# A change to a kernel

A Trainium2 kernel in raw Bass. Each change is traced through the code before it is run; then its result is given, and at the end why.

## The inputs

From the reference program:

~~~python
kernel_name = 'mk_decoder_preln_d1_seqx_r8_98e28b'
~~~

The reference program's inputs, by name, type and shape:

~~~text
x: float32 [64, 128, 128]
ctx_1024: float32 [64, 77, 128]
L0_attn_Wqkv: float32 [128, 384]
L0_attn_Wo: float32 [128, 128]
L0_attn_bo: float32 [128]
L0_xattn_Wq: float32 [128, 128]
L0_xattn_bq: float32 [128]
L0_xattn_Wk: float32 [128, 128]
L0_xattn_bk: float32 [128]
L0_xattn_Wv: float32 [128, 128]
L0_xattn_bv: float32 [128]
L0_xattn_Wo: float32 [128, 128]
L0_xattn_bo: float32 [128]
L0_xattn_w1: float32 [64, 3]
L0_xattn_b1: float32 [64]
L0_xattn_w2: float32 [64, 64]
L0_xattn_b2: float32 [64]
L0_xattn_w3: float32 [1, 64]
L0_xattn_b3: float32 [1]
L0_ffn_gate_w: float32 [8, 128]
L0_ffn_w_gate: float32 [512, 128]
L0_ffn_w_up: float32 [512, 128]
L0_ffn_w_down: float32 [128, 512]
L0_ffn_A1: float32 [8, 16, 128]
L0_ffn_B1: float32 [8, 512, 16]
L0_ffn_A3: float32 [8, 16, 128]
L0_ffn_B3: float32 [8, 512, 16]
L0_ffn_A2: float32 [8, 16, 512]
L0_ffn_B2: float32 [8, 128, 16]
~~~

## The kernel

This version passes the check below. Parts that the changes do not touch are left out, as marked.

~~~python
import math
import concourse.bass as bass
from concourse import mybir
from contextlib import ExitStack
F32 = mybir.dt.float32
F32R = mybir.dt.float32r
BF16 = mybir.dt.bfloat16
F16 = mybir.dt.float16
ACT = mybir.ActivationFunctionType
ALU = mybir.AluOpType
AX = mybir.AxisListType
B, T, C, H, DK = 64, 128, 128, 16, 8
# ... lines 13 to 17 left out
def need(eng, sem, value):
    if isinstance(value, int) and value <= 0:
        return
    eng.wait_ge(sem, value)
# ... lines 22 to 91 left out
def self_attention(nc, X, ST, MEAN, RSTD, ln, constants, dram, load_later, load_context):
# ... lines 93 to 95 left out
    with ctx:
# ... lines 97 to 102 left out
        SQ, SK, M, O, R, L = ps("SQ", 1024), ps("SK", 1024), ps("M", 512), ps("O", 512), ps("R", 512), ps("L", 512)
# ... lines 104 to 153 left out
        max_ready = sem("max_ready")
# ... lines 155 to 165 left out
        onT_sb = sem("onT_sb")
        proj_ps = sem("proj_ps")
        x_done = sem("x_done")
        def real(b):
            return not isinstance(b, int) or 0 <= b < B
# ... lines 171 to 246 left out
        def _(act):
# ... lines 248 to 276 left out
            def onT_copy(b):
                act.wait_ge(onT_ps, b + 1)
                need(act, proj_ps, b)
                nc.scalar.copy(onT[:], R[:, 0:T]).then_inc(onT_sb, 1)
# ... lines 281 to 315 left out
        def _(dve):
# ... lines 317 to 336 left out
            def row_max(b, h, p):
                dve.wait_ge(sq_ps, 2 * b + h + 1)
                need(dve, mT_ps, b - 1)
                nc.vector.tensor_reduce(mx[:, p, 2 * JH * h:2 * JH * h + 2 * JH],
                                        SQ[:].rearrange("q (j k) -> q j k", k=T), AX.X, ALU.max).then_inc(max_ready, 1)
            def norm(b):
                dve.wait_ge(oT_ps, b + 1)
                sums = R[:, 0:2 * T].rearrange("q (u x) -> q u x", x=32)[:, :, 0:2 * DK + 2]
# ... lines 345 to 412 left out
        def _(pe):
            mm, tr = nc.tensor.matmul, nc.tensor.transpose
# ... lines 415 to 421 left out
            def qkv(b):
                pe.wait_ge(xnT_sb, b + 1)
                mm(M[:, 0:3 * C], xnT[:], wqkv[:], start=True, stop=True).then_inc(qkv_ps, 1)
# ... lines 425 to 429 left out
            def product(pair, a, h, k, weights, moving, stop):
                rows = slice(64 * h + 32 * a, 64 * h + 32 * a + 32)
                return mm(bank(pair, a), weights[rows, k], moving[rows].rearrange("c j t -> c (j t)"),
                          start=False, stop=stop)
            def both_scores(b, h, k, i, now, then):
                after, hs, ks = b + h + 1, 1 - h, (k + h + 1) % RING
                queries, keys = HQK[:, :, 0:T], HQK[:, :, T:2 * T]
                if then:
                    need(pe, max_ready, 2 * after + hs)
                    for a in range(2):
                        mm(bank(SQ, a), identb[:], causal[:], start=True, stop=False)
                if now:
# ... lines 442 to 446 left out
                    for a in range(2):
                        g = 2 * h + a
                        mm(bank(SK, a), pick_row[:], shift[:, k % 2, JH * g:JH * g + JH, :].rearrange("c j t -> c (j t)"),
# ... lines 450 to 465 left out
            def max_transpose(b, p):
                pe.wait_ge(max_ready, 2 * b + 2)
                need(pe, x_done, b - 3)
                tr(L[0:H, 0:T], mx[:, p, :], ident[:]).then_inc(mT_ps, 1)
            def pv(b, h, k):
# ... lines 471 to 474 left out
                for e in range(2):
                    for t in range(4):
                        head = 2 * t + e
                        at = 256 * e + 32 * (4 * h + t)
                        last = mm(O[32 * t:32 * t + 32, h * T:h * T + T], VA[:, k].rearrange("k e x -> k (e x)")[:, at:at + 32],
# ... lines 480 to 482 left out
            def o_transpose(b):
                pe.wait_ge(o_sb, b + 1)
                need(pe, onT_sb, b)
                for h in range(2):
                    last = tr(R[:, h * T:(h + 1) * T], o[:, h * T:(h + 1) * T], ident[:])
                last.then_inc(oT_ps, 1)
            def on_transpose(b):
                pe.wait_ge(o_norm, b + 1)
                tr(R[:, 0:T], on[:], ident[:]).then_inc(onT_ps, 1)
            def project(b):
                pe.wait_ge(onT_sb, b + 1)
                need(pe, x_done, b)
                pe.wait_ge(mT_sb, b + 4 if not isinstance(b, int) else min(b + 4, B))
                mm(L[:, T:T + C], onT[:], wo[:], start=True, stop=True).then_inc(proj_ps, 1)
            pe.wait_ge(first_loaded, 32)
            def step(n, k, i):
# ... lines 499 to 513 left out
                if real(n + 1):
                    max_transpose(n + 1, (k + 1) % 2)
# ... lines 516 to 523 left out
def cross_attention(nc, X, ST, MEAN, RSTD, ln, constants, loaded, context, ffn, dram):
    GROUP = 4
    RINGS = 3
    SLOTS = RINGS * GROUP
    ROUNDS = B // GROUP
    LAG = GROUP + 3
# ... lines 530 to 534 left out
    HIDDEN = slice(3 * T, 3 * T + GROUP * H)
    ORDER = CROSS_ORDER
    ctx = ExitStack()
    with ctx:
# ... lines 539 to 544 left out
        SQ, SK, M, O, R = ps("SQ", 1536), ps("SK", 1024), ps("M", 512), ps("O", 512), ps("R", 512)
# ... lines 546 to 551 left out
        w1s = sb("w1s", [128, 3, 64])
        w2p = sb("w2p", [64, 128])
        w3r = sb("w3r", [64, 128])
# ... lines 555 to 580 left out
        qk = sb("qk", [C, GROUP])
        FEAT = sb("FEAT", [128, 3, SLOTS * H])
        h1 = sb("h1", [64, GROUP * H])
        h2 = sb("h2", [64, GROUP * H])
        lt = sb("lt", [128, GROUP * H])
        CF = sb("CF", [128, GROUP * H])
        cfs = lt
        cfd = sb("cfd", [H, GROUP * H])
# ... lines 589 to 618 left out
        prepared = sem("prepared")
# ... lines 620 to 633 left out
        max_ready = sem("max_ready")
# ... lines 635 to 643 left out
        sim_ready = sem("sim_ready")
        zv_ready = sem("zv_ready")
        var_ready = sem("var_ready")
        mlp_ps = sem("mlp_ps")
        mlp_act = sem("mlp_act")
# ... lines 649 to 665 left out
        onT_sb = sem("onT_sb")
# ... lines 667 to 670 left out
        PREPARED = 7
        def real(b):
            return 0 <= b < B
        def mlp_round(n):
            r = (n - GROUP - 1) // GROUP
            return r if (n - GROUP - 1) % GROUP == 0 and 0 <= r < ROUNDS else None
# ... lines 677 to 679 left out
        def of_group(tile, r):
            p = r % RINGS
            return tile[:, p * GROUP * H:(p + 1) * GROUP * H]
# ... lines 683 to 711 left out
        def _(pool):
# ... lines 713 to 730 left out
            def similarity(r):
                part = slice(r % RINGS * GROUP, r % RINGS * GROUP + GROUP)
                pool.wait_ge(k_sb, GROUP * (r + 1))
                need(pool, mlp_ps, 3 * (r - RINGS) + 1)
                nc.gpsimd.tensor_tensor(qk[:], qsum[:, part], ksum[:, part], ALU.mult).then_inc(qk_ready, 1)
                pool.wait_ge(qk_ready, r + 1)
                nc.gpsimd.tensor_tensor(of_group(FEAT[:, 0], r).rearrange("c (s h) -> c s h", h=H),
                                        headsel[:].unsqueeze(1).to_broadcast([C, GROUP, H]),
                                        qk[:].unsqueeze(2).to_broadcast([C, GROUP, H]), ALU.mult).then_inc(sim_ready, 1)
            def variance(i):
                cols = slice(slot(2 * i) * H, slot(2 * i) * H + 2 * H)
                need(pool, mlp_ps, 3 * (2 * i // GROUP - RINGS) + 1)
# ... lines 743 to 746 left out
                nc.gpsimd.tensor_tensor(FEAT[:, 2, cols], zv[:], zr[:, i % 2], ALU.mult).then_inc(var_ready, 1)
# ... lines 748 to 753 left out
            def key_masks(b):
                need(pool, sq_ps, b - 1)
                for part, (tile, keys) in enumerate(((KMH, HK), (KML, LK))):
                    if part == 1:
# ... lines 758 to 766 left out
            for n in STEPS:
                if n % 2 == 1 and real(n - 2):
                    variance((n - 3) // 2)
                if mlp_round(n + 1) is not None:
# ... lines 771 to 775 left out
                if real(n + 2):
                    low(n + 2)
                    key_masks(n + 2)
                if n + 6 < SLOTS:
                    fill(n + 6)
                if 1 <= n <= 4:
                    nc.gpsimd.memset(P[:, n - 1], 0.0).then_inc(p_set, 1)
        @block.scalar
        def _(act):
            def xcT_copy(b):
                act.wait_ge(xcT_ps, b + 1)
                need(act, qkv_ps, b)
                nc.scalar.copy(xcT[:], M[:, 512 - T - TC:512]).then_inc(xcT_sb, 1)
            def qkv_copy(b):
                s = slot(b)
                act.wait_ge(qkv_ps, b + 1)
                need(act, qbl_ready, b - SLOTS + 1)
                need(act, sim_ready, b // GROUP - RINGS + 1)
                nc.scalar.activation(QK[:, s, 0:T], M[:, 0:T], ACT.Identity, bias=bq[:],
                                     accum_out=qsum[:, s:s + 1]).then_inc(q_sb, 1)
                nc.scalar.activation(QK[:, s, T:T + TC], M[:, T:T + TC], ACT.Identity, bias=bk[:],
                                     accum_out=ksum[:, s:s + 1]).then_inc(k_sb, 1)
                if b < VRING:
                    act.wait_ge(va_set, 2 * b + 2)
                need(act, pv_ps, 2 * (b - VRING) + 2)
                v = M[0:TC, T + TC:2 * T + TC].rearrange("k (u e d) -> k e u d", e=2, d=DK)
                units = VA[0:TC, b % VRING, :, 0:32 * (H // 2)].rearrange("k e (u x) -> k e u x", x=32)
                nc.scalar.copy(units[:, :, :, 0:DK], v).then_inc(v_sb, 1)
            def mT_copy(b):
                act.wait_ge(mT_ps, b + 1)
                if b < SLOTS:
                    act.wait_ge(mT_set, b + 1)
                nc.scalar.activation(mT[0:H, slot(b)], O[0:H, 2 * T:3 * T], ACT.Copy, scale=-1.0).then_inc(mT_sb, 1)
            def exp_e(b):
                act.wait_ge(neg_ps, b + 1)
                need(act, z1_done, b - 1)
                need(act, e2_ready, b - 1)
                two = SQ[:, 0:1024].rearrange("q (n x) -> q n x", n=2)[:, :, 0:6 * TC]
                nc.scalar.activation(E1[:, b % 2, 0:12 * TC].rearrange("q (n x) -> q n x", n=2), two, ACT.Exp, scale=1.0 / R8)
                nc.scalar.activation(E1[:, b % 2, 12 * TC:16 * TC], SQ[:, 1024:1024 + 4 * TC], ACT.Exp,
                                     scale=1.0 / R8).then_inc(e1_ready, 1)
            def scaled(b):
                s = slot(b)
                act.wait_ge(cf_ready, 2 * (b // GROUP) + 2)
                need(act, qm_ready, 2 * b - 2)
                need(act, qbl_ready, b - 1)
                nc.scalar.activation(QBH[:, b % 2], QK[:, s, 0:T], ACT.Copy, scale=cfc[:, s:s + 1]).then_inc(qbh_ready, 1)
                if b > 0:
                    act.wait_ge(m_row[(b - 1) % 2], 64 * ((b - 1) // 2 + 1))
                nc.scalar.activation(row[:], mT[0:H, s].bitcast(F32), ACT.Copy, scale=cfh[:, s:s + 1]).then_inc(row_sb, 1)
            def exps(b, h):
                act.wait_ge(sk_ps, 2 * b + h + 1)
                need(act, pv_ps, 2 * b + h - 3)
                if b < 2:
                    act.wait_ge(p_set, 4)
                nc.scalar.activation(P[0:TC, (2 * b + h) % 4, :], SK[0:TC, :], ACT.Exp).then_inc(p_ready, 1)
            def o_copy(b):
                act.wait_ge(pv_ps, 2 * b + 2)
                need(act, oT_ps, b)
                nc.scalar.copy(o[:], O[:, 0:2 * T]).then_inc(o_sb, 1)
            def onT_copy(b):
                act.wait_ge(onT_ps, b + 1)
                need(act, proj_ps, b)
                nc.scalar.copy(onT[:], R[:, 2 * T:3 * T]).then_inc(onT_sb, 1)
            def gelu1(r):
                act.wait_ge(mlp_ps, 3 * r + 1)
                nc.scalar.activation(h1[:], R[0:64, HIDDEN], ACT.Gelu, bias=b1s[:]).then_inc(mlp_act, 1)
            def gelu2(r):
                act.wait_ge(mlp_ps, 3 * r + 2)
                nc.scalar.activation(h2[:], R[0:64, HIDDEN], ACT.Gelu, bias=b2[:]).then_inc(mlp_act, 1)
            def inverse_t(r):
                act.wait_ge(bounded, r + 1)
                need(act, cf_ready, 2 * r)
                nc.scalar.activation(CF[:], lt[:], ACT.Exp, scale=-1.0).then_inc(mlp_act, 1)
            def weight_high(i):
                name, scale = list(FFN_WEIGHTS)[i], list(FFN_WEIGHTS.values())[i][2]
                act.wait_ge(weights_loaded, 16 * len(FFN_WEIGHTS))
                nc.scalar.activation(hi[name][:], raw[name], ACT.Copy, scale=scale).then_inc(high, 1)
            act.wait_ge(loaded, ALL_LOADED)
            act.wait_ge(ffn_loaded, 16 * len(FFN_CONSTANTS))
            rows4 = ident[:].rearrange("k (g r) -> k g r", r=32)[:, :, 0:1]
            for n in STEPS:
                r = mlp_round(n)
                if real(n - LAG):
                    exps(n - LAG, 0)
                if real(n - LAG + 1):
                    scaled(n - LAG + 1)
                if real(n + 2):
                    xcT_copy(n + 2)
                if r is not None:
                    gelu1(r)
                if real(n - LAG - 1):
                    o_copy(n - LAG - 1)
                if r is not None:
                    gelu2(r)
                if real(n):
                    mT_copy(n)
                if real(n + 2):
                    qkv_copy(n + 2)
                if real(n - LAG):
                    exps(n - LAG, 1)
                if r is not None:
                    inverse_t(r)
                if real(n - LAG - 1):
                    onT_copy(n - LAG - 1)
                if real(n):
                    exp_e(n)
                if 0 <= n - B - 2 < len(FFN_WEIGHTS):
                    weight_high(n - B - 2)
                if n == B + LAG - 1:
                    ln.root(act, 5, 0, 56)
                if n == -2:
                    ln.root(act, 4, 48, B)
                    nc.scalar.copy(heads[:].rearrange("h (g k) -> h g k", k=TC),
                                   ident[:, 0:H].unsqueeze(2).to_broadcast([128, H, TC])).then_inc(heads_set, 1)
                if n == 1:
                    nc.scalar.copy(pick[:], rows4.to_broadcast([128, QUADS, T])).then_inc(pick_set, 1)
                    act.wait_ge(bias_ps, 1)
                    nc.scalar.copy(bias_high[:], R[0:2, 0:C]).then_inc(bias_sb, 1)
        @block.vector
        def _(dve):
            dve.wait_ge(loaded, ALL_LOADED)
            dve.wait_ge(ffn_loaded, 16 * len(FFN_CONSTANTS))
            def weight_low(i):
                name, scale = list(FFN_WEIGHTS)[i], list(FFN_WEIGHTS.values())[i][2]
                dve.wait_ge(high, i + 1)
                nc.vector.scalar_tensor_tensor(lo[name][:], raw[name], scale, hi[name][:].bitcast(F32),
                                               ALU.mult, ALU.subtract).then_inc(low_done, 1)
            def prepare():
                for f, scale in enumerate((1.0 / (T * TC * R8), 1.0 / (T * R8), 1.0 / (T * (TC - 1)))):
                    nc.vector.tensor_scalar(w1s[:, f, :], w1b[:, f, :], scale, None, ALU.mult).then_inc(prepared, 1)
                nc.vector.memset(w2p[:, 64:128], 0.0).then_inc(prepared, 1)
                nc.vector.tensor_copy(w2p[:, 0:64], w2[:]).then_inc(prepared, 1)
                nc.vector.tensor_copy(w3r[:], w3[:].to_broadcast([64, 128])).then_inc(prepared, 1)
                nc.vector.scalar_tensor_tensor(b1s[:], w1c[:], -1.0 / (TC * (TC - 1)), b1[:], ALU.mult,
                                               ALU.add).then_inc(prepared, 1)
            def split_bias():
                dve.wait_ge(bias_sb, 1)
                nc.vector.scalar_tensor_tensor(bias[:], bias_high[:].bitcast(F32), ident[0:2, 1:2], R[0:2, 0:C], ALU.mult,
                                               ALU.subtract).then_inc(prepared, 1)
            def layernorm(b):
                need(dve, xcT_ps, b - 1)
                nc.vector.tensor_scalar(xn[:, b % 2, :], X[:, b * C:b * C + C], MEAN[:, b:b + 1], RSTD[:, b:b + 1],
                                        ALU.subtract, ALU.mult).then_inc(xn_ready, 1)
            def cast(b):
                dve.wait_ge(q_sb, b + 1)
                dve.wait_ge(k_sb, b + 1)
                need(dve, sk_ps, 2 * (b - SLOTS) + 2)
                nc.vector.tensor_copy(HK[:, slot(b), 0:TC], QK[:, slot(b), T:T + TC]).then_inc(h_ready, 1)
                need(dve, sq_ps, b - QRING + 1)
                nc.vector.tensor_copy(HQ[:, b % QRING], QK[:, slot(b), 0:T]).then_inc(h_ready, 1)
            def row_max(b):
                dve.wait_ge(sq_ps, b + 1)
                need(dve, mlp_ps, 3 * (b // GROUP - RINGS) + 1)
                m = FEAT[:, 1, columns(b)]
                two = SQ[:, 0:1024].rearrange("q (n x) -> q n x", n=2)[:, :, 0:6 * TC]
                nc.vector.tensor_reduce(m[:, 0:12].rearrange("q (n j) -> q n j", n=2),
                                        two.rearrange("q n (j k) -> q n j k", k=TC), AX.X, ALU.max).then_inc(max_ready, 1)
                nc.vector.tensor_reduce(m[:, 12:16], SQ[:, 1024:1024 + 4 * TC].rearrange("q (j k) -> q j k", k=TC), AX.X,
                                        ALU.max).then_inc(max_ready, 1)
            def sum_e(b):
                dve.wait_ge(e1_ready, b + 1)
                nc.vector.tensor_reduce(ZS[:, 0, columns(b)], E1[:, b % 2].rearrange("q (h k) -> q h k", k=TC), AX.X,
                                        ALU.add).then_inc(z1_done, 1)
            def sum_e2(b):
                dve.wait_ge(e2_ready, b + 1)
                nc.vector.tensor_reduce(ZS[:, 1, columns(b)], E2[:].rearrange("q (h k) -> q h k", k=TC), AX.X,
                                        ALU.add).then_inc(z2_done, 1)
            def bound(r):
                dve.wait_ge(mlp_ps, 3 * r + 3)
                need(dve, mlp_act, 3 * r)
                nc.vector.tensor_scalar(lt[:], R[:, HIDDEN], b3[:], LOG_T_MIN, ALU.add, ALU.max).then_inc(bounded, 1)
            def inverse_sums(i):
                cols = slice(slot(2 * i) * H, slot(2 * i) * H + 2 * H)
                dve.wait_ge(z1_done, 2 * i + 2)
                need(dve, var_ready, i - 1)
                nc.vector.reciprocal(zr[:, i % 2], ZS[:, 0, cols]).then_inc(zr_ready, 1)
            def factors(r):
                part = slice(r % RINGS * GROUP, r % RINGS * GROUP + GROUP)
                dve.wait_ge(mlp_act, 3 * r + 3)
                need(dve, row_sb, GROUP * (r - RINGS + 1))
# ... lines 957 to 959 left out
                nc.vector.scalar_tensor_tensor(by_slot(cfs[:]), by_slot(CF[:]), 0.5,
                                               headsel[:].unsqueeze(1).to_broadcast([C, GROUP, H]), ALU.mult,
                                               ALU.mult).then_inc(cf_step, 1)
                nc.vector.scalar_tensor_tensor(by_slot(cfd[:]), by_slot(CF[0:H]), 0.5,
                                               ident[0:H, 0:H].unsqueeze(1).to_broadcast([H, GROUP, H]), ALU.mult,
                                               ALU.mult).then_inc(cf_step, 1)
                dve.wait_ge(cf_step, 2 * r + 1)
                nc.vector.tensor_reduce(cfc[:, part], by_slot(cfs[:]), AX.X, ALU.add).then_inc(cf_ready, 1)
                dve.wait_ge(cf_step, 2 * r + 2)
                nc.vector.tensor_reduce(cfh[:, part], by_slot(cfd[:]), AX.X, ALU.add).then_inc(cf_ready, 1)
# ... lines 970 to 975 left out
            def norm(b):
                dve.wait_ge(oT_ps, b + 1)
                sums = R[:, 0:2 * T].rearrange("q (u x) -> q u x", x=32)[:, :, 0:2 * DK + 2]
# ... lines 979 to 992 left out
            for n in STEPS:
# ... lines 994 to 1006 left out
                if r is not None:
                    bound(r)
                if real(n - LAG - 1) and r is None:
# ... lines 1010 to 1012 left out
                if r is not None and real(n - LAG - 1):
# ... lines 1014 to 1018 left out
                if r is not None:
                    factors(r)
                if n == -3:
                    ln.variance(dve, 4, 48, B)
                if n == -1:
                    ln.inverse(dve, 4, 48, B)
                if 0 <= n - B - 3 < len(FFN_WEIGHTS):
                    weight_low(n - B - 3)
                if n == B + LAG - 1:
                    dve.wait_ge(rows_done, 56)
                    ln.variance(dve, 5, 0, 56)
                if n == B + LAG:
                    ln.inverse(dve, 5, 0, 56)
                if n == 0:
                    prepare()
                if n == 2:
                    split_bias()
                    nc.vector.memset(HK[:, :, TC:T].bitcast(F32), 0.0).then_inc(pads_set, 1)
                if n == 3:
                    nc.vector.memset(LK[:, :, TC:T].bitcast(F32), 0.0).then_inc(pads_set, 1)
                if n == 4:
                    nc.vector.memset(shift[:].bitcast(F32), 0.0).then_inc(shift_set, 1)
            dve.wait_ge(rows_done, B)
            dve.wait_ge(low_done, len(FFN_WEIGHTS))
        @block.tensor
        def _(pe):
            mm, tr = nc.tensor.matmul, nc.tensor.transpose
            def bank(pair, a):
                return pair[:, a * JH * T:(a + 1) * JH * T]
            def xc_transpose(b):
                pe.wait_ge(xn_ready, b + 1)
                pe.wait_ge(cx_loaded[b % 4], 16 * (b // 4 + 1))
                need(pe, v_sb, b)
                need(pe, x_done, b - LAG - 3)
                at = 512 - T - TC
                tr(M[:, at:at + T], xn[:, b % 2, :], ident[:])
                tr(M[:, at + T:512], cx[:, b % 4, :], ident[0:TC, 0:TC]).then_inc(xcT_ps, 1)
            def qkv(b):
                pe.wait_ge(xcT_sb, b + 1)
                mm(M[:, 0:T], wq[:], xcT[:, 0:T], start=True, stop=True)
                mm(M[:, T:T + TC], wk[:], xcT[:, T:T + TC], start=True, stop=True)
                mm(M[0:TC, T + TC:2 * T + TC], xcT[:, T:T + TC], wv[:], start=True, stop=True).then_inc(qkv_ps, 1)
            PARTS = ((HQ, KMH), (HQ, KML), (LQ, KMH))
            def scores(b, first, last, part):
                g = ORDER[first // JH]
                rows = slice(32 * g, 32 * g + 32)
                queries, keys = PARTS[part]
                at = first // 6 * 512 + first % 6 * TC
                j = first % JH
                n = last - first
                return mm(SQ[:, at:at + n * TC], queries[rows, b % QRING],
                          keys[rows, b % 2, j:j + n].rearrange("c j k -> c (j k)"), start=(part == 0 and n == JH),
                          stop=(part == 2), skip_group_check=True)
            def scores_outer(b):
                pe.wait_ge(h_ready, 2 * b + 2)
                pe.wait_ge(l_ready, 2 * b + 2)
                pe.wait_ge(km_ready, 2 * b + 2)
                need(pe, e1_ready, b)
                for part in range(3):
                    scores(b, 0, 4, part)
                    last = scores(b, 8, 12, part)
                last.then_inc(outer_ps, 1)
            def scores_inner(b):
                scores(b, 12, 16, 0)
                pe.wait_ge(outer_ps, b + 1)
                for part in range(3):
                    if part > 0:
                        scores(b, 12, 16, part)
                    scores(b, 4, 6, part)
                    last = scores(b, 6, 8, part)
                last.then_inc(sq_ps, 1)
            def max_transpose(b):
                pe.wait_ge(max_ready, 2 * b + 2)
                need(pe, o_sb, min(b - LAG, B))
                tr(O[0:H, 2 * T:3 * T], FEAT[:, 1, columns(b)], ident[:]).then_inc(mT_ps, 1)
            def subtract_max(b):
                pe.wait_ge(mT_sb, b + 1)
                if b == 0:
                    pe.wait_ge(heads_set, 1)
                for a, n in enumerate((6, 6, 4)):
# ... lines 1099 to 1105 stand in the diff
                    pe.wait_ge(shift_set, 1)
                    pe.wait_ge(pick_set, 1)
                if h == 0:
                    pe.wait_ge(qm_ready, 2 * b + 2)
                    pe.wait_ge(m_row[b % 2], 64 * (b // 2 + 1))
                quads = [(a, slice(32 * (2 * h + a), 32 * (2 * h + a) + 32), 32 * (2 * h + a)) for a in range(2)]
                for a, _, r in quads:
                    mm(bank(SK, a), pick[:, r // 32], shift[:, b % 2].rearrange("c j t -> c (j t)"),
                       start=True, stop=False)
                for part, (keys, queries) in enumerate(((HK, QMH), (HK, QML), (LK, QMH))):
# ... lines 1116 to 1121 stand in the diff
                if b == 0:
                    pe.wait_ge(p_set, 4)
                if h == 0:
                    pe.wait_ge(v_sb, b + 1)
                    need(pe, o_sb, b)
                    pe.wait_ge(mT_sb, min(b + LAG + 1, B))
                for e in range(2):
                    for t in range(4):
                        head = 2 * t + e
                        u = 4 * h + t
                        last = mm(O[32 * t:32 * t + 32, h * T:h * T + T],
                                  VA[:, b % VRING].rearrange("k e x -> k (e x)")[:, 256 * e + 32 * u:256 * e + 32 * u + 32],
                                  P[:, (2 * b + h) % 4, head * T:head * T + T], start=(h == 0 and e == 0), stop=(e == 1),
                                  skip_group_check=True)
                last.then_inc(pv_ps, 1)
            def filler(where, count):
                for _ in range(count):
                    mm(where, pick[:, 0], heads[:, 0:512], start=True, stop=True)
            def o_transpose(b, r):
                pe.wait_ge(o_sb, b + 1)
                need(pe, onT_sb, b)
                if r is not None:
                    pe.wait_ge(bounded, r + 1)
                for h in range(2):
                    last = tr(R[:, h * T:h * T + T], o[:, h * T:h * T + T], ident[:])
                last.then_inc(oT_ps, 1)
            def on_transpose(b):
                pe.wait_ge(o_norm, b + 1)
                tr(R[:, 2 * T:3 * T], on[:], ident[:]).then_inc(onT_ps, 1)
            def project(b):
                pe.wait_ge(onT_sb, b + 1)
                pe.wait_ge(v_sb, min(b + LAG + 4, B))
                if b == 0:
# ... lines 1155 to 1176 stand in the diff
            mm(R[0:2, 0:C], bv[:].to_broadcast([C, 2]), wo[:], start=True, stop=False)
            mm(R[0:2, 0:C], ones_row[:], bo[:], start=False, stop=True).then_inc(bias_ps, 1)
            for n in STEPS:
                r = mlp_round(n)
                if n == 2:
                    pe.wait_ge(pick_set, 1)
                if n == B:
                    pe.wait_ge(e1_ready, B)
                if real(n - LAG - 2):
                    project(n - LAG - 2)
                if 2 <= n < LAG:
                    filler(SK[:, 0:512], 4)
                if real(n - LAG):
                    by_key(n - LAG, 0)
                if real(n):
                    scores_outer(n)
                    scores_inner(n)
                if real(n - LAG - 1):
                    pv(n - LAG - 1, 1)
                if r is not None:
                    mlp1(r, n)
                if real(n + 2):
                    xc_transpose(n + 2)
                if real(n + 2):
                    qkv(n + 2)
                if r is not None:
                    mlp2(r)
                elif real(n - LAG - 1):
# ... lines 1205 to 1220 stand in the diff
                    subtract_max(n)
                if real(n - LAG - 1):
                    on_transpose(n - LAG - 1)
                if real(n - LAG):
                    pv(n - LAG, 0)
FFN_WEIGHTS = dict(
    w1=([C, 512], "L0_ffn_w_gate", 1.0), w3=([C, 512], "L0_ffn_w_up", 1.0),
    b1=([C, 512], "L0_ffn_B1", 2.0), b3=([C, 512], "L0_ffn_B3", 2.0),
    a=([C, 256], "a13", 1.0), r=([C, 4, 256], "down_a2", 1.0), b2=([C, C], "L0_ffn_B2", 2.0))
FFN_CONSTANTS = dict(ident=([128, 128], F32, "ident"), identb=([128, 128], BF16, "identb"),
                     gw=([C, 8], F32, "L0_ffn_gate_w"), tri=([128, 8, 8], F32, "tri"))
def ffn_tiles(nc, ctx):
    lo = {n: ctx.enter_context(nc.sbuf_tensor(f"fl_{n}", shape, F32R)) for n, (shape, _, _) in FFN_WEIGHTS.items()}
    hi = {n: ctx.enter_context(nc.sbuf_tensor(f"fh_{n}", shape, F32R)) for n, (shape, _, _) in FFN_WEIGHTS.items()}
    plain = {n: ctx.enter_context(nc.sbuf_tensor(f"fc_{n}", shape, dt)) for n, (shape, dt, _) in FFN_CONSTANTS.items()}
    return lo, hi, plain, ctx.enter_context(nc.semaphore("ff_loaded"))
def expert_ffn(nc, psum, X, MEAN, RSTD, ln, hi, lo, plain, out_dram):
    E8, R = 8, 16
    NB = 2
    G = B // NB
    NT = NB * T
    UNITS = 4
    RANKED, ROUTE = 8, 13
    ctx = ExitStack()
    with ctx:
        def sb(name, shape, dt=F32):
            return ctx.enter_context(nc.sbuf_tensor("ff_" + name, shape, dt))
        def sem(name):
            return ctx.enter_context(nc.semaphore("ff_" + name))
        W = [(hi["w1"], lo["w1"]), (hi["w3"], lo["w3"])]
        BB = [(hi["b1"], lo["b1"]), (hi["b3"], lo["b3"])]
        A, RD, B2 = (hi["a"], lo["a"]), (hi["r"], lo["r"]), (hi["b2"], lo["b2"])
        ident, identb, gw, tri = (plain[n] for n in ("ident", "identb", "gw", "tri"))
        NMR = sb("NMR", [128, B])
        xn = sb("xn", [128, NB, C])
        xT = sb("xT", [C, NT])
        XX = [sb("XH", [C, 2, NT], F32R), sb("XL", [C, 2, NT], F32R)]
        AA = [sb("AH", [C, 2, NT], F32R), sb("AL", [C, 2, NT], F32R)]
        M = sb("M", [128, 2, NT])
        ZZ = [sb("ZH", [C, 2, 2, 2, NT], F32R), sb("ZL", [C, 2, 2, 2, NT], F32R)]
        lg = sb("lg", [128, NB, E8])
        above = sb("above", [128, NB, E8, E8])
        equal = sb("equal", [128, NB, E8, E8])
        rank = sb("rank", [128, NB, E8])
        pick = sb("pick", [128, 2, NB, E8])
        ahead_by = sb("ahead_by", [128, NB, E8])
        second = sb("second", [128, NB, E8])
        gap = sb("gap", [128, NB])
        th = sb("th", [128, NB])
        ohx = sb("ohx", [128, 2, NB, E8, R], BF16)
        wt = sb("wt", [128, 2, 2, NB])
        V = sb("V", [128, 2, NB, 2, E8])
        SG = sb("SG", [128, 2, 2 * NT])
        GU = sb("GU", [128, 2, 2 * NT])
        GG = [sb("GH", [128, 4, 2 * NT], F32R), sb("GL", [128, 4, 2 * NT], F32R)]
        zt = sb("zt", [128, NB, 2, C])
        zz = sb("zz", [128, NB, C])
        ZT = [sb("ZTH", [C, NT], F32R), sb("ZTL", [C, NT], F32R)]
        shift_ready = sem("shift_ready")
        xn_ready = sem("xn_ready")
        xT_ps = sem("xT_ps")
        xT_sb = sem("xT_sb")
        xh_ready = sem("xh_ready")
        xl_ready = sem("xl_ready")
        logits_ps = sem("logits_ps")
        a_ps = sem("a_ps")
        ah_done = sem("ah_done")
        al_done = sem("al_done")
        route = sem("route")
        ohx_ready = sem("ohx_ready")
        th_ready = sem("th_ready")
        wt_ready = sem("wt_ready")
        v_ready = sem("v_ready")
        mask_ps = sem("mask_ps")
        mask_sb = sem("mask_sb")
        z_done = sem("z_done")
        up_ps = sem("up_ps")
        silu_done = sem("silu_done")
        gu_done = sem("gu_done")
        gh_done = sem("gh_done")
# ... lines 1301 to 1322 left out
        def real(g):
            return not isinstance(g, int) or 0 <= g < G
# ... lines 1325 to 1337 left out
        def _(pool):
# ... lines 1339 to 1342 left out
            def slot_inputs(g, p):
                pool.wait_ge(mask_sb, g + 1)
                for s in range(2):
                    for part, done in enumerate((ah_done, al_done)):
                        pool.wait_ge(done, g + 1)
                        need(pool, up_ps, UNITS * (g - 2) + 2 * s + 2)
                        nc.gpsimd.tensor_tensor(ZZ[part][:, p, s], AA[part][:].bitcast(F32),
# ... lines 1350 to 1358 left out
        def _(act):
# ... lines 1360 to 1381 left out
            def spread(g):
                act.wait_ge(route, ROUTE * g + RANKED + 2)
                need(act, mask_ps, g)
                nc.scalar.copy(ohx[:].rearrange("n s b e r -> n (s b e) r"),
                               pick[:].rearrange("n s b e -> n (s b e)").unsqueeze(2)
                               .to_broadcast([128, 2 * NB * E8, R])).then_inc(ohx_ready, 1)
# ... lines 1388 to 1448 left out
        def _(dve):
# ... lines 1450 to 1511 left out
            def slot_z(g, p):
# ... lines 1513 to 1515 left out
                for n in range(NB):
                    z = Y[n][:].rearrange("t (s c) -> t s c", s=2)[:, :, C:2 * C].rearrange("t s (e r) -> t s e r", r=R)
                    nc.vector.tensor_tensor(zt[:, n].rearrange("t s (e r) -> t (s e) r", r=R),
                                            z.rearrange("t s e r -> t s e r"),
                                            V[:, p, n].unsqueeze(3).to_broadcast([128, 2, E8, R]),
# ... lines 1521 to 1579 left out
        def _(pe):
            mm, tr = nc.tensor.matmul, nc.tensor.transpose
            def three(out, w, x, start, stop, **kw):
                mm(out, w[0], x[0], start=start, stop=False, **kw)
                mm(out, w[0], x[1], start=False, stop=False, **kw)
                return mm(out, w[1], x[0], start=False, stop=stop, **kw)
# ... lines 1586 to 1591 left out
            def logits(g):
                pe.wait_ge(xT_sb, g + 1)
                for n in range(NB):
                    last = mm(BF[:, n * E8:(n + 1) * E8], xT[:, n * T:(n + 1) * T], gw[:], start=True, stop=True)
# ... lines 1596 to 1630 left out
            def down(g, k):
# ... lines 1632 to 1638 left out
                for c in range(2):
                    f = 2 * u + c
                    for n in range(NB):
                        out = Y[n][:, s * 2 * C:(s + 1) * 2 * C]
                        h, l = (t[:, k % 4, c * NT + n * T:c * NT + (n + 1) * T] for t in GG)
                        mm(out, h, RD[0][:, f, :], start=(s == 0 and f == 0), stop=False, skip_group_check=True)
                        mm(out, h, RD[1][:, f, :], start=False, stop=False, skip_group_check=True)
                        last = mm(out, l, RD[0][:, f, :], start=False, stop=(s == 1 and f == 3), skip_group_check=True)
# ... lines 1647 to 1776 left out
~~~

## The check

Each version is built for the chip and then run in the instruction-level simulator with its race detector on. The run must end, and the outputs must be finite and agree with the reference within bounds. A version can fail by a data race, a semaphore race, a deadlock, NaN or inf, wrong values, a read of memory that it has not written, or a refusal by the build. The simulator fills memory that was never written with NaN and refuses most reads of bytes that still belong to an earlier tile.

## Change 1, to the kernel above

~~~diff
--- before.py
+++ after.py
@@ -1099,7 +1099,23 @@
                     last = mm(SQ[:, 512 * a:512 * a + n * TC], mT[:, slot(b)], heads[:, 6 * a * TC:(6 * a + n) * TC],
                               start=False, stop=True, skip_group_check=True)
                 last.then_inc(neg_ps, 1)
-            def by_key(b, h):
+            def mlp1(r, n):
+                pe.wait_ge(var_ready, GROUP * (r + 1) // 2)
+                pe.wait_ge(sim_ready, r + 1)
+                pe.wait_ge(max_ready, 2 * GROUP * (r + 1))
+                need(pe, onT_sb, n - LAG - 1)
+                if r == 0:
+                    pe.wait_ge(prepared, PREPARED + 1)
+                for f in range(3):
+                    last = mm(R[0:64, HIDDEN], w1s[:, f, :], of_group(FEAT[:, f], r), start=(f == 0), stop=(f == 2))
+                last.then_inc(mlp_ps, 1)
+            def mlp2(r):
+                pe.wait_ge(mlp_act, 3 * r + 1)
+                mm(R[:, HIDDEN], w2p[:], h1[:], start=True, stop=True).then_inc(mlp_ps, 1)
+            def mlp3(r):
+                pe.wait_ge(mlp_act, 3 * r + 2)
+                mm(R[:, HIDDEN], w3r[:], h2[:], start=True, stop=True).then_inc(mlp_ps, 1)
+            def by_key(b, h, r=None):
                 need(pe, p_ready, 2 * b + h)
                 if b == 0 and h == 0:
                     pe.wait_ge(pads_set, 2)
@@ -1116,6 +1132,8 @@
                     for a, rows, _ in quads:
                         last = mm(bank(SK, a), keys[rows, slot(b)],
                                   queries[rows, b % 2].rearrange("c j t -> c (j t)"), start=False, stop=(part == 2))
+                    if part == 0 and r is not None:
+                        mlp3(r)
                 last.then_inc(sk_ps, 1)
             def pv(b, h):
                 pe.wait_ge(p_ready, 2 * b + h + 1)
@@ -1155,22 +1173,6 @@
                     pe.wait_ge(prepared, PREPARED + 1)
                 mm(M[:, 0:C], minus_ones[:], bias[:], start=True, stop=False)
                 mm(M[:, 0:C], onT[:], wo[:], start=False, stop=True).then_inc(proj_ps, 1)
-            def mlp1(r, n):
-                pe.wait_ge(var_ready, GROUP * (r + 1) // 2)
-                pe.wait_ge(sim_ready, r + 1)
-                pe.wait_ge(max_ready, 2 * GROUP * (r + 1))
-                need(pe, onT_sb, n - LAG - 1)
-                if r == 0:
-                    pe.wait_ge(prepared, PREPARED + 1)
-                for f in range(3):
-                    last = mm(R[0:64, HIDDEN], w1s[:, f, :], of_group(FEAT[:, f], r), start=(f == 0), stop=(f == 2))
-                last.then_inc(mlp_ps, 1)
-            def mlp2(r):
-                pe.wait_ge(mlp_act, 3 * r + 1)
-                mm(R[:, HIDDEN], w2p[:], h1[:], start=True, stop=True).then_inc(mlp_ps, 1)
-            def mlp3(r):
-                pe.wait_ge(mlp_act, 3 * r + 2)
-                mm(R[:, HIDDEN], w3r[:], h2[:], start=True, stop=True).then_inc(mlp_ps, 1)
             pe.wait_ge(ones_set, 2)
             pe.wait_ge(loaded, ALL_LOADED)
             pe.wait_ge(ffn_loaded, 16 * len(FFN_CONSTANTS))
@@ -1205,16 +1207,14 @@
                     if n >= B:
                         filler(SQ[:, 0:512], 6)
                     o_transpose(n - LAG - 1, r)
-                def maxima():
-                    if real(n):
-                        max_transpose(n)
-                    if r is not None:
-                        mlp3(r)
                 if 2 <= n < LAG:
                     filler(SK[:, 512:1024], 6)
-                maxima()
+                if real(n):
+                    max_transpose(n)
                 if real(n - LAG):
-                    by_key(n - LAG, 1)
+                    by_key(n - LAG, 1, r)
+                elif r is not None:
+                    mlp3(r)
                 if r is not None and real(n - LAG - 1):
                     o_transpose(n - LAG - 1, r)
                 if real(n):
~~~

### Trace

1. The diff, hunk by hunk.
   - Hunk 1 places `mlp1`, `mlp2` and `mlp3` ahead of `by_key`, with R columns `HIDDEN`, `FEAT`, `h1`, `h2` and semaphores `mlp_ps`, `mlp_act`. It also gives `by_key` a parameter `r=None`.
   - Hunk 2 calls `mlp3(r)` inside the part loop of `by_key`, after part 0, while SK is being accumulated.
   - Hunk 3 deletes the old definitions of the three functions.
   - Hunk 4 removes `maxima`, calls `max_transpose(n)` directly, passes `r` to `by_key(n - LAG, 1, r)`, and adds `elif r is not None: mlp3(r)`.

2. Hunks 1 and 3. The moved bodies match the deleted ones line for line: same waits (`var_ready`, `sim_ready`, `max_ready`, `onT_sb`, `prepared`, `mlp_act`), same operands, same increments. All are defined before the `STEPS` loop calls them. The names they use (`of_group`, `HIDDEN`, `PREPARED`) come from the enclosing function. The other call, `by_key(n - LAG, 0)`, leaves `r` as None, so it issues no `mlp3`. This move has no effect by itself.

3. Is `mlp3` issued exactly once for each r? `mlp_round(n)` gives r at n = 5 + 4r, so n = 5, 9, 13, ..., 65 for r = 0..15. With LAG = 7:
   - n = 5: `real(-2)` is false, and the `elif` calls `mlp3(0)`.
   - n = 9: b = 2, and `by_key(2, 1, 1)` calls it in part 0 only.
   - n = 37: r = 8, b = 30, the same.
   - n = 65: r = 15, b = 58 is real, and `max_transpose` is skipped because `real(65)` is false.
   The `part == 0` test sits outside the loop over `a`, so there is one call. `mlp_ps` still rises 3r+1, 3r+2, 3r+3 from `mlp1`, `mlp2`, `mlp3`, all on one queue and in that order. The final count is 48, as before.

4. Can the new place of `mlp3` deadlock? Trip n = 9, b = 2, r = 1. Before `mlp3` the tensor queue now needs `need(pe, p_ready, 2 * b + h)`, that is p_ready >= 5. The fifth increment is `exps(2, 0)`, the first scalar item of step 9. It waits for sk_ps >= 5, given by `by_key(2, 0)` earlier in the tensor step, and for pv_ps >= 1, long past. `mlp3` then waits for mlp_act >= 5. Two earlier rounds' worth give 3 (round 0), then `gelu1(1)` 4 and `gelu2(1)` 5. `gelu2` needs mlp_ps >= 5, from `mlp2(1)`, issued before `max_transpose`.

5. What stands in front of `gelu2` on the scalar queue: `scaled(3)`, `xcT_copy(11)`, `gelu1(1)`, `o_copy(1)`. `scaled(3)` waits for cf_ready >= 2, qm_ready >= 4, qbl_ready >= 2 and a row DMA of block 2, all of which concern earlier factors. `xcT_copy(11)` needs the transpose issued before `mlp2`. `o_copy(1)` needs pv_ps >= 4, from `pv(1, 1)` issued before `mlp1`. The scalar wait on the h = 1 scores, `exps(2, 1)`, comes after `gelu2`, so the tensor engine holding `sk_ps` back during `mlp3` blocks nothing `mlp3` needs.

6. After `mlp3`, does `bound` depend on the unfinished scores? `bound(1)` waits for mlp_ps >= 6 and mlp_act >= 3. The vector items before it in the step (lines 994 to 1006) are left out, but the printed `row_max`, `cast` and sums wait on sq_ps, q_sb, k_sb, e1_ready, e2_ready, z1_done, var_ready, mlp_ps of an earlier round or sk_ps for slots 12 blocks back. None names the h = 1 increment of block 2. `o_transpose(1, 1)` then waits for bounded >= 2 after `by_key`. `exps(2, 1)` precedes `inverse_t`, so `factors` is only reached after `sk_ps` 6, and the tensor engine delivers that without waiting on `factors`. At n = 65 the same holds with mlp_act >= 47, given by `gelu2(15)`. No cycle forms.

7. Does `mlp3`, with `start=True`, break an open accumulation? The SK groups opened by `mm(bank(SK, a), pick...` are open in both SK banks with `stop=False`. The Trainium skill's PSUM page says a first matmul clears the bits of its own 2 KiB bank over the quadrants written. SQ 1536, SK 1024, M, O and R 512 each total 4096 fp32 columns, all 8 banks, so R is a separate bank from SK. R itself has no open group: the bias matmuls ahead of the loop end with `stop=True`, `mlp1` stops at f = 2, `mlp2` stops at once, and the rest of R is transposes that add nothing. The SK bits survive and parts 1 and 2 still accumulate.

8. Who else touches bank R while `mlp3` writes columns 384..447?
   - Scalar: `gelu2` has finished by `mlp_act` 3r+2. `onT_copy(n-LAG-2)` precedes `gelu1` and was awaited in `mlp1` by `need(pe, onT_sb, n - LAG - 1)`. The next `onT_copy` needs this step's `on_transpose`.
   - Vector: `norm(n-LAG-1)` waits for oT_ps from an `o_transpose` issued after `mlp3`. `bound` waits for `mlp_ps` 3r+3. The previous `norm` is behind the awaited `onT_copy`.
   - `split_bias` is covered at r = 0 by `PREPARED + 1`.
   No reader overlaps the write.

9. Row tiles: the score matmuls use 32-row slices and `mlp3` uses 64 rows. The skill's PSUM page makes trouble only of different row tiles in one bank. Here the targets are SK and R. The next R writer, `o_transpose`, is held by `bounded`.

10. Did part 0 of `by_key(b, 1)` rely on the wait that used to precede it? It writes SK; the reader `exps(b, 0)` is ordered by p_ready >= 2b+1. It reads `QMH` and `shift`, which the h = 0 call awaited in full: qm_ready >= 2b+2 and m_row at 64 per use. `HK` for slot(b) was awaited in `scores_outer(b)`. `max_transpose` was already ahead of the moved wait. The coverage is complete without `mlp_act`.

11. Buffers and increments: `h2` is read by `mlp3(r)` and rewritten by `gelu2(r+1)` after mlp_ps >= 3r+5, so it is safe. `last` inside `by_key` is local, and `mlp3` uses no shared name; `last.then_inc(sk_ps, 1)` still sits on the part 2 matmul. Operands of `mlp3` are unchanged, SBUF into PSUM.

12. Weighing: the riskiest new access is the `start=True` write of R in the middle of the open SK groups. The separate bank closes it for accumulation, and `pe.wait_ge(mlp_act, 3 * r + 2)` with the earlier `onT_sb` wait closes it against readers. The possible cycle through `exps(b, 1)` is closed because `gelu2` precedes it. A pass is expected.

Verdict before the run: it passes the check (chance of passing: 94 in 100).

### Result

The version deadlocked.

~~~text
DeadlockException: Deadlock detected!
simulate(): machine quiescent with 22 timeline(s) still parked — deadlock:
  core 0 I-10094: parked on SemWait { wait: SyncWait { sync_type: semaphore, id: 190, ant_name: Some("xa_mlp_act"), wait_mode: sem_ge_imm, wait_value: Some(98), wait_reg: None }, receive_overhead_ns: 29 }
  core 0 I-3508: parked on SemWait { wait: SyncWait { sync_type: semaphore, id: 197, ant_name: Some("xa_row_sb"), wait_mode: sem_ge_imm, wait_value: Some(2), wait_reg: None }, receive_overhead_ns: 0 }
  core 0 I-4154: parked on SemWait { wait: SyncWait { sync_type: semaphore, id: 195, ant_name: Some("xa_qbh_ready"), wait_mode: sem_ge_imm, wait_value: Some(2), wait_reg: None }, receive_overhead_ns: 35 }
  core 0 I-5413: parked on SemWait { wait: SyncWait { sync_type: semaphore, id: 201, ant_name: Some("xa_sk_ps"), wait_mode: sem_ge_imm, wait_value: Some(1), wait_reg: None }, receive_overhead_ns: 4 }
[cut]
~~~

## Trying a fix

The first parked wait is `xa_mlp_act` >= 98, that is `3 * r + 2` in `mlp3` with r = 32. Real rounds end at 15, needing 47, and `mlp_act` ends at 48. The change named the new parameter of `by_key` `r`, but `for a, _, r in quads:` rebinds it to `32 * (2 * h + a)`. After that loop it is 32 for h = 0 and 96 for h = 1, never None. At n = 7 `by_key(0, 0)` therefore calls `mlp3(32)` before its `sk_ps` increment. `exps(0, 0)` stays parked on `xa_sk_ps` >= 1; `scaled(1)` stands behind it, so `xa_qbh_ready` and `xa_row_sb` never reach 2. The rest of the message is cut. The round needs its own name; renaming the parameter and its uses leaves the older pick loop alone.

~~~diff
--- before.py
+++ after.py
@@ -1116,5 +1116,5 @@
                 pe.wait_ge(mlp_act, 3 * r + 2)
                 mm(R[:, HIDDEN], w3r[:], h2[:], start=True, stop=True).then_inc(mlp_ps, 1)
-            def by_key(b, h, r=None):
+            def by_key(b, h, mlp_r=None):
                 need(pe, p_ready, 2 * b + h)
                 if b == 0 and h == 0:
@@ -1133,6 +1133,6 @@
                         last = mm(bank(SK, a), keys[rows, slot(b)],
                                   queries[rows, b % 2].rearrange("c j t -> c (j t)"), start=False, stop=(part == 2))
-                    if part == 0 and r is not None:
-                        mlp3(r)
+                    if part == 0 and mlp_r is not None:
+                        mlp3(mlp_r)
                 last.then_inc(sk_ps, 1)
             def pv(b, h):
~~~

No loop in `by_key` binds `mlp_r`, so h = 0 calls issue no `mlp3`, and h = 1 calls issue one with the true round only at n = 9, 13, ..., 65. The waits become 5 to 47, all supplied by `gelu2`, which precedes `exps(b, 1)`. The repair adds no wait or storage. The remaining risk is the intended placement, now first reached: `mlp3` writes R inside open SK groups, in another bank, and left-out vector lines might add an order. That risk looks small. Chance of passing: 93 in 100.

The patched version passed the check.

The pass confirms the cause: with the round under its own name, the same placement of `mlp3` runs to the end with right values; it was not run on a chip. The patch cures the fault. It adds no wait and gives up no part of the change, since `mlp3` still stands between parts 0 and 1 of the h = 1 scores. No other printed use in `by_key` needs mending.

## Why change 1 failed

The deciding rule is Python's, read from the code: a loop target is an ordinary local name, so a `for` loop overwrites a parameter of the same name, and the overwritten value outlives the loop. Before the change `by_key` had no parameter `r` and read `r` only as the row offset in `pick[:, r // 32]`, while `mlp3` received its round from the `STEPS` loop. A chip would hang too (not run): no increment can bring `mlp_act` to the value waited for.

The trace in hindsight. Step 2 went wrong first: "`by_key(n - LAG, 0)`, leaves `r` as None, so it issues no `mlp3`". The parameter's value was assumed to last through the body. The printed `for a, _, r in quads:` stands between the signature and the new test, with `r // 32` used on the next line. Running `by_key(0, 0)` by hand shows it.

Step 3 inherits the error: its count of one `mlp3` for each round holds only if `r` survives the loop. Step 4 starts at b = 2, which is never reached, and takes 5 as the value waited for; its "Two earlier rounds' worth" is one round. Step 6 finds no cycle, but a wait beyond the total count needs none. Step 11 checks `last` for a name clash and says "`mlp3` uses no shared name", passing over `r`. Step 12 falls with these. What steps 7 and 8 argue about bank R fits the patched version, which passed with `mlp3` in the same place.

To carry over. When a change adds a parameter to an existing Python helper, look for every rebinding of that name in the body, loop targets included, that can run before the new use. Then compute the wait value of the first call and compare it with the semaphore's total count.
